# A change to a kernel

A Trainium2 kernel in raw Bass. Each change is traced through the code before it is run; then its result is given, and at the end why.

## The inputs

The reference program's inputs, by name, type and shape:

~~~text
r_dense_x: float32 [2048, 128]
ids: int32 [2048, 26]
tbl_0: float32 [1250, 128]
tbl_1: float32 [125000, 128]
tbl_2: float32 [1000, 128]
tbl_3: float32 [1000, 128]
tbl_4: float32 [12500, 128]
tbl_5: float32 [1250, 128]
tbl_6: float32 [12500, 128]
tbl_7: float32 [12500, 128]
tbl_8: float32 [1250, 128]
tbl_9: float32 [1250, 128]
tbl_10: float32 [12500, 128]
tbl_11: float32 [12500, 128]
tbl_12: float32 [1250, 128]
tbl_13: float32 [12500, 128]
tbl_14: float32 [1000, 128]
tbl_15: float32 [1000, 128]
tbl_16: float32 [12500, 128]
tbl_17: float32 [1000, 128]
tbl_18: float32 [12500, 128]
tbl_19: float32 [1250, 128]
tbl_20: float32 [1250, 128]
tbl_21: float32 [1250, 128]
tbl_22: float32 [1000, 128]
tbl_23: float32 [1000, 128]
tbl_24: float32 [1250, 128]
tbl_25: float32 [1000, 128]
W_top1: float32 [479, 512]
b_top1: float32 [512]
W_top2: float32 [512, 256]
b_top2: float32 [256]
W_top3: float32 [256, 1]
~~~

## The kernel

This version passes the check below.

~~~python
from contextlib import ExitStack
import numpy as np
import concourse.bass as bass
from concourse import mybir
F32 = mybir.dt.float32
F32R = mybir.dt.float32r
I32 = mybir.dt.int32
ALU = mybir.AluOpType
ACT = mybir.ActivationFunctionType
P = 128
D = 128
TABLES = 26
F = TABLES + 1
FPAD = 32
HID1, HID2 = 512, 256
HALF = 2 * P
KEPT = 6
CHUNKS, VROWS = 8, 125
PAIRS = KEPT // 2
GATHERED = TABLES - KEPT
TURN = 4
TURNS = GATHERED // TURN
ROWS_IN = 16 * TURN
Z_COLS = [(1, 8), (9, 6), (15, 6), (21, 6)]
Z_WIDTH = 8
GROUP = 4
BATCH = 8
BATCHES = P // GROUP // BATCH
RECTS = [(0, 2, 3, 5), (0, 5, 3, 8), (1, 0, 3, 11), (1, 3, 3, 14), (2, 0, 3, 18), (2, 3, 3, 20),
         (3, 0, 3, 24), (3, 3, 3, 26), (0, 0, 2, 2)]
RECT_AT = [sum(r[3] for r in RECTS[:n]) for n in range(len(RECTS))]
ZP_ROWS = [P, P, RECT_AT[-1], D]
ZP_CHUNKS = len(ZP_ROWS)
USES = 4 * TURNS + 2 * PAIRS
TURN_USE = [2, 8, 15, 21]
PAIR_USE = [[0, 1, 7], [13, 14, 20]]
MLP_OUTS = HID1 // P + HID2 // P + 1
def turn_use(i, r):
    return TURN_USE[r % 4] + USES * (r // 4)
def pair_use(a, p):
    return PAIR_USE[a % 2][p] + USES * (a // 2)
def bass_dlrm_tower(nc, dense_t, ids_gathered, ids_kept, gathered, kept, w1, b1, w2, b2, w3, out):
    B = ids_gathered.shape[0]
    LOOPS = B // P // 4
    with ExitStack() as ctx:
        def sb(name, shape, dt=F32):
            return ctx.enter_context(nc.sbuf_tensor(name, shape, dt))
        def pb(name, shape):
            return ctx.enter_context(nc.psum_tensor(name, shape, F32))
        def sem(name):
            return ctx.enter_context(nc.semaphore(name))
        ident = sb("ident", [P, P])
        nought, turnstile = sb("nought", [P, 1]), sb("turnstile", [P, 4])
        row_int, row_no = sb("row_int", [P, CHUNKS], I32), sb("row_no", [P, CHUNKS])
        table_hi = sb("table_hi", [VROWS, KEPT, CHUNKS, D], F32R)
        table_lo = sb("table_lo", [VROWS, KEPT, CHUNKS, D], F32R)
        ids_now = sb("ids_now", [P, 4, GATHERED], I32)
        rows = sb("rows", [P, 4, GATHERED, D])
        ids_row = sb("ids_row", [P, 2, KEPT, HALF], I32)
        hot = sb("hot", [P, 2, CHUNKS, HALF], F32R)
        stage = [sb(f"stage{i}", [P, KEPT + 1, HALF]) for i in range(2)]
        feat = [sb(f"feat{i}", [P, P, FPAD]) for i in range(2)]
        z = [sb(f"z{i}", [P, Z_WIDTH, HALF]) for i in range(2)]
        zp = [sb(f"zp{i}", [P, ZP_CHUNKS, HALF]) for i in range(2)]
        w1_sb = sb("w1_sb", [P, ZP_CHUNKS, HID1])
        w2_sb = sb("w2_sb", [P, HID1 // P, HID2])
        w3_sb = sb("w3_sb", [P, HID2 // P])
        b1_sb = sb("b1_sb", [P, HID1 // P])
        b2_sb = sb("b2_sb", [P, HID2 // P])
        hid1 = sb("hid1", [P, HID1 // P, HALF])
        hid2 = sb("hid2", [P, HID2 // P, HALF])
        y = sb("y", [1, HALF])
        ps_feat = [pb(f"ps_feat{i}", [P, 512]) for i in range(2)]
        ps_gram = [pb(f"ps_gram{i}", [P, BATCH, P]) for i in range(2)]
        ps_mlp = [pb(f"ps_mlp{i}", [P, 512]) for i in range(2)]
        constants_set = sem("constants_set")
        ident_ready = sem("ident_ready")
        row_no_ready = sem("row_no_ready")
        pads_ready = sem("pads_ready")
        weights_landed = sem("weights_landed")
        table_landed = [sem(f"table_landed{n}") for n in range(KEPT)]
        hi_ready, lo_ready = sem("hi_ready"), sem("lo_ready")
        ids_landed = [sem(f"ids_landed{r}") for r in range(4)]
        rows_landed = [[sem(f"rows_landed{r}_{n}") for n in range(TURNS)] for r in range(4)]
        passed = sem("passed")
        ids_row_landed = [sem(f"ids_row_landed{a}") for a in range(2)]
        dense_landed = [sem(f"dense_landed{a}") for a in range(2)]
        hot_built = sem("hot_built")
        hot_used = sem("hot_used")
        turned = sem("turned")
        emptied = [sem("emptied0"), sem("emptied1")]
        staged_used = sem("staged_used")
        gram_done = sem("gram_done")
        z_copied = [sem("z_copied0"), sem("z_copied1")]
        packed = [sem("packed0"), sem("packed1")]
        mlp_done = sem("mlp_done")
        mlp_copied = sem("mlp_copied")
        y_written = sem("y_written")
        y_free = sem("y_free")
        block = ctx.enter_context(nc.Block())
        PACK_IN = 16 * (len(RECTS) + 1)
        def lent(n):
            if n < 4:
                return z[n // 2][0:VROWS, 4 * (n % 2):4 * (n % 2 + 1), :].rearrange("p c d -> p (c d)")
            return rows[0:VROWS, 3, CHUNKS * (n - 4):CHUNKS * (n - 3), :].rearrange("p c d -> p (c d)")
        @block.sync
        def _(sp):
            def load_ids(at, r):
                sp.dma_start(ids_now[:, r, :], ids_gathered[bass.ds(at, P), :]).then_inc(ids_landed[r], 16)
            def load_half(at, a):
                sp.dma_start(ids_row[:, a, :, :], ids_kept[:, bass.ds(at, HALF)].partition_broadcast(P)
                             ).then_inc(ids_row_landed[a], 16)
            def load_dense(at, a):
                sp.dma_start(stage[a][:, KEPT, :], dense_t[:, bass.ds(at, HALF)]).then_inc(dense_landed[a], 16)
            def pack(i, a):
                for e in range(2):
                    sp.wait_ge(z_copied[e], BATCHES // 2 * (4 * i + 2 * a + 2))
                for (q, c, width, height), at in zip(RECTS, RECT_AT):
                    sp.dma_start(zp[a][at:at + height, 0:width, :],
                                 z[a][FPAD * q:FPAD * q + height, c:c + width, :]).then_inc(packed[a], 16)
                sp.dma_start(zp[a][:, ZP_CHUNKS - 1, :], dense_t[:, bass.ds((2 * i + a) * HALF, HALF)]
                             ).then_inc(packed[a], 16)
            def load_table(n):
                sp.dma_start(lent(n), kept[n].rearrange("(p c) d -> p (c d)", c=CHUNKS)
                             ).then_inc(table_landed[n], 16)
            load_ids(0, 0)
            for n in range(4):
                load_table(n)
            load_half(0, 0)
            for n in range(4, KEPT):
                load_table(n)
            load_ids(P, 1)
            load_dense(0, 0)
            load_half(HALF, 1)
            load_ids(2 * P, 2)
            load_dense(HALF, 1)
            load_ids(3 * P, 3)
            sp.dma_start(w1_sb[:], w1).then_inc(weights_landed, 16)
            sp.dma_start(w2_sb[:], w2.rearrange("(k p) m -> p k m", p=P)).then_inc(weights_landed, 16)
            sp.dma_start(w3_sb[:], w3).then_inc(weights_landed, 16)
            sp.dma_start(b1_sb[:], b1).then_inc(weights_landed, 16)
            sp.dma_start(b2_sb[:], b2).then_inc(y_free, 16)
            with sp.Fori(0, LOOPS - 1) as i:
                for a in range(2):
                    sp.wait_ge(hot_built, KEPT * (2 * i + a + 1))
                    load_half((2 * i + a + 2) * HALF, a)
                    for r in range(2 * a, 2 * a + 2):
                        for n in range(TURNS):
                            sp.wait_ge(rows_landed[r][n], ROWS_IN * (i + 1))
                        load_ids((4 * i + r + 4) * P, r)
                    sp.wait_ge(staged_used, 2 * (2 * i + a + 1))
                    load_dense((2 * i + a + 2) * HALF, a)
                    pack(i, a)
            pack(LOOPS - 1, 0)
            pack(LOOPS - 1, 1)
        @block.gpsimd
        def _(pool):
            def gather(i, r):
                pool.wait_ge(ids_landed[r], 16 * (i + 1))
                nc.gpsimd.tensor_tensor(turnstile[:, r:r + 1], nought[:], nought[:], ALU.add).then_inc(passed, 1)
                for n in range(TURNS):
                    for f in range(TURN * n, TURN * (n + 1)):
                        nc.gpsimd.indirect_dma_start(
                            rows[:, r, f, :], None, gathered[f],
                            bass.IndirectOffsetOnAxis(ap=ids_now[:, r, f:f + 1], axis=0),
                        ).then_inc(rows_landed[r][n], 16)
            nc.gpsimd.iota(row_int[:], [[1, CHUNKS]], base=0, channel_multiplier=CHUNKS).then_inc(row_no_ready, 1)
            pool.wait_ge(constants_set, 2)
            nc.gpsimd.affine_select(out=ident[:], in_=ident[:], compare_op=ALU.not_equal, fill=1.0, base=0,
                                    pattern=[[-1, P]], channel_multiplier=1).then_inc(ident_ready, 1)
            for r in range(4):
                if r == 3:
                    pool.wait_ge(hi_ready, KEPT)
                    pool.wait_ge(lo_ready, KEPT)
                gather(0, r)
            with pool.Fori(1, LOOPS) as i:
                for r in range(4):
                    pool.wait_ge(turned, TURNS * (4 * i + r - 3))
                    pool.wait_ge(passed, 4 * i + r)
                    gather(i, r)
        def emptied_before(use, i, bank):
            return USES // 2 * i + (use - bank + 1) // 2
        @block.tensor
        def _(pe):
            def bank_free(use, i):
                if use >= 2 or not isinstance(i, int) or i > 0:
                    pe.wait_ge(emptied[use % 2], emptied_before(use, i, use % 2))
            def turn(i, r):
                for n in range(TURNS):
                    use = turn_use(i, r) + n
                    pe.wait_ge(rows_landed[r % 4][n], ROWS_IN * (i + r // 4 + 1))
                    bank_free(use, i)
                    for k in range(TURN):
                        mm = nc.tensor.transpose(ps_feat[use % 2][:, k * P:(k + 1) * P],
                                                 rows[:, r % 4, TURN * n + k, :], ident[:])
                    mm.then_inc(turned, 1)
            def look_up(i, a, p):
                use = pair_use(a, p)
                bank_free(use, i)
                for k in range(2):
                    pe.wait_ge(hot_built, KEPT * (2 * i + a) + 2 * p + k + 1)
                    for c in range(CHUNKS):
                        for table in (table_hi, table_lo):
                            mm = nc.tensor.matmul(ps_feat[use % 2][:, k * HALF:(k + 1) * HALF],
                                                  table[:, 2 * p + k, c, :], hot[0:VROWS, k, c, :],
                                                  start=(c == 0 and table is table_hi),
                                                  stop=(c == CHUNKS - 1 and table is table_lo))
                    mm.then_inc(hot_used, 1)
            def products(i, r):
                for e in range(2):
                    pe.wait_ge(emptied[e], emptied_before(turn_use(i, r) + TURNS, i, e))
                pe.wait_ge(staged_used, 4 * i + r + 1)
                x = feat[r % 2]
                for m in range(BATCHES):
                    b = BATCHES * r + m
                    if b >= 2 or not isinstance(i, int) or i > 0:
                        pe.wait_ge(z_copied[b % 2], BATCHES * 2 * i + b // 2)
                    for c in range(BATCH):
                        s = GROUP * (BATCH * m + c)
                        mm = nc.tensor.matmul(
                            ps_gram[b % 2][:, c, 0:GROUP * F],
                            x[:, s:s + GROUP, :].rearrange("d s f -> d (s f)"),
                            x[:, s:s + GROUP, 0:F], start=True, stop=True)
                    mm.then_inc(gram_done, 1)
            def mlp(i, a):
                pe.wait_ge(packed[a], PACK_IN * (i + 1))
                u = MLP_OUTS * a
                base = MLP_OUTS * 2 * i
                for n in range(HID1 // P):
                    if n >= 2:
                        pe.wait_ge(mlp_copied, base + u + n - 1)
                    for c, height in enumerate(ZP_ROWS):
                        mm = nc.tensor.matmul(ps_mlp[(u + n) % 2][:, 0:HALF], w1_sb[0:height, c, n * P:(n + 1) * P],
                                              zp[a][0:height, c, :], start=(c == 0), stop=(c == ZP_CHUNKS - 1))
                    mm.then_inc(mlp_done, 1)
                u += HID1 // P
                pe.wait_ge(mlp_copied, base + u)
                for n in range(HID2 // P):
                    for c in range(HID1 // P):
                        mm = nc.tensor.matmul(ps_mlp[(u + n) % 2][:, 0:HALF], w2_sb[:, c, n * P:(n + 1) * P],
                                              hid1[:, c, :], start=(c == 0), stop=(c == HID1 // P - 1))
                    mm.then_inc(mlp_done, 1)
                u += HID2 // P
                pe.wait_ge(mlp_copied, base + u)
                for c in range(HID2 // P):
                    mm = nc.tensor.matmul(ps_mlp[u % 2][0:1, 0:HALF], w3_sb[:, c:c + 1], hid2[:, c, :],
                                          start=(c == 0), stop=(c == HID2 // P - 1))
                mm.then_inc(mlp_done, 1)
            pe.wait_ge(ident_ready, 1)
            pe.wait_ge(hi_ready, KEPT)
            pe.wait_ge(lo_ready, KEPT)
            look_up(0, 0, 0)
            look_up(0, 0, 1)
            turn(0, 0)
            look_up(0, 0, 2)
            turn(0, 1)
            look_up(0, 1, 0)
            products(0, 0)
            look_up(0, 1, 1)
            turn(0, 2)
            look_up(0, 1, 2)
            products(0, 1)
            pe.wait_ge(weights_landed, 16 * 4)
            with pe.Fori(0, LOOPS - 1) as i:
                turn(i, 3)
                look_up(i, 2, 0)
                products(i, 2)
                look_up(i, 2, 1)
                turn(i, 4)
                look_up(i, 2, 2)
                products(i, 3)
                mlp(i, 0)
                turn(i, 5)
                look_up(i, 3, 0)
                products(i, 4)
                look_up(i, 3, 1)
                turn(i, 6)
                look_up(i, 3, 2)
                products(i, 5)
                mlp(i, 1)
            last = LOOPS - 1
            products(last, 2)
            mlp(last, 0)
            turn(last, 3)
            products(last, 3)
            mlp(last, 1)
        def copy_turned(eng, copy, ns, i, r):
            for n in ns:
                use = turn_use(i, r) + n
                eng.wait_ge(turned, TURNS * (4 * i + r) + n + 1)
                copy(feat[r % 2][:, :, TURN * n:TURN * (n + 1)].rearrange("d s f -> d f s"),
                     ps_feat[use % 2][:].rearrange("d (f s) -> d f s", f=TURN)).then_inc(emptied[use % 2], 1)
        def copy_products(eng, copy, ms, i, r):
            for m in ms:
                b = BATCHES * r + m
                eng.wait_ge(gram_done, BATCHES * 4 * i + b + 1)
                s = P * (r % 2) + GROUP * BATCH * m
                for j in range(GROUP):
                    for q, (g, width) in enumerate(Z_COLS):
                        at = F * j + g
                        last = copy(
                            z[r // 2 % 2][FPAD * q:FPAD * (q + 1), 0:width, s + j:s + GROUP * BATCH:GROUP],
                            ps_gram[b % 2][FPAD * j:FPAD * (j + 1), :, at:at + width].rearrange("p b c -> p c b"))
                last.then_inc(z_copied[b % 2], 1)
        ACT_TURNS, DVE_TURNS = [0, 2, 4], [1, 3]
        ACT_BATCHES, DVE_BATCHES = [0, 2], [1, 3]
        @block.scalar
        def _(act):
            copy = nc.scalar.copy
            def stage_pair(i, a, p):
                use = pair_use(a, p)
                act.wait_ge(hot_used, KEPT * (2 * i + a) + 2 * p + 2)
                if a >= 2:
                    act.wait_ge(staged_used, 2 * (2 * i + a - 1))
                copy(stage[a % 2][:, 2 * p:2 * p + 2, :], ps_feat[use % 2][:].rearrange("d (f s) -> d f s", f=2)
                     ).then_inc(emptied[use % 2], 1)
            def mlp_results(i, a):
                u = MLP_OUTS * (2 * i + a)
                for n in range(HID1 // P):
                    act.wait_ge(mlp_done, u + n + 1)
                    nc.scalar.activation(hid1[:, n, :], ps_mlp[(MLP_OUTS * a + n) % 2][:, 0:HALF], ACT.Relu,
                                         bias=b1_sb[:, n:n + 1]).then_inc(mlp_copied, 1)
                v = HID1 // P
                for n in range(HID2 // P):
                    act.wait_ge(mlp_done, u + v + n + 1)
                    nc.scalar.activation(hid2[:, n, :], ps_mlp[(MLP_OUTS * a + v + n) % 2][:, 0:HALF], ACT.Relu,
                                         bias=b2_sb[:, n:n + 1]).then_inc(mlp_copied, 1)
                v += HID2 // P
                act.wait_ge(mlp_done, u + v + 1)
                act.wait_ge(y_free, 16 * (2 * i + a + 1))
                copy(y[:], ps_mlp[(MLP_OUTS * a + v) % 2][0:1, 0:HALF]).then_inc(mlp_copied, 1)
                act.wait_ge(mlp_copied, u + v + 1)
                act.dma_start(out[bass.ds((2 * i + a) * HALF, HALF), :].rearrange("b o -> o b"), y[:]
                              ).then_inc(y_free, 16)
            for n in range(KEPT):
                act.wait_ge(table_landed[n], 16)
                copy(table_hi[:, n, :, :].rearrange("p c d -> p (c d)"), lent(n)).then_inc(hi_ready, 1)
            act.wait_ge(lo_ready, KEPT)
            act.wait_ge(pads_ready, 2)
            stage_pair(0, 0, 0)
            stage_pair(0, 0, 1)
            copy_turned(act, copy, ACT_TURNS, 0, 0)
            stage_pair(0, 0, 2)
            copy_turned(act, copy, ACT_TURNS, 0, 1)
            stage_pair(0, 1, 0)
            copy_products(act, copy, ACT_BATCHES, 0, 0)
            stage_pair(0, 1, 1)
            copy_turned(act, copy, ACT_TURNS, 0, 2)
            stage_pair(0, 1, 2)
            copy_products(act, copy, ACT_BATCHES, 0, 1)
            act.wait_ge(weights_landed, 16 * 4)
            with act.Fori(0, LOOPS - 1) as i:
                copy_turned(act, copy, ACT_TURNS, i, 3)
                stage_pair(i, 2, 0)
                copy_products(act, copy, ACT_BATCHES, i, 2)
                stage_pair(i, 2, 1)
                copy_turned(act, copy, ACT_TURNS, i, 4)
                stage_pair(i, 2, 2)
                copy_products(act, copy, ACT_BATCHES, i, 3)
                mlp_results(i, 0)
                copy_turned(act, copy, ACT_TURNS, i, 5)
                stage_pair(i, 3, 0)
                copy_products(act, copy, ACT_BATCHES, i, 4)
                stage_pair(i, 3, 1)
                copy_turned(act, copy, ACT_TURNS, i, 6)
                stage_pair(i, 3, 2)
                copy_products(act, copy, ACT_BATCHES, i, 5)
                mlp_results(i, 1)
            last = LOOPS - 1
            copy_products(act, copy, ACT_BATCHES, last, 2)
            mlp_results(last, 0)
            copy_turned(act, copy, ACT_TURNS, last, 3)
            copy_products(act, copy, ACT_BATCHES, last, 3)
            mlp_results(last, 1)
            act.wait_ge(y_free, 16 * (2 * LOOPS + 1))
        @block.vector
        def _(dve):
            copy = nc.vector.tensor_copy
            def build_pair(i, a, p):
                if p == 0:
                    dve.wait_ge(ids_row_landed[a % 2], 16 * (i + a // 2 + 1))
                for k in range(2):
                    if a > 0 or p > 0:
                        dve.wait_ge(hot_used, KEPT * (2 * i + a) + 2 * (p - 1) + k + 1)
                    for c in range(CHUNKS):
                        op = nc.vector.tensor_scalar(hot[0:VROWS, k, c, :], ids_row[0:VROWS, a % 2, 2 * p + k, :],
                                                     row_no[0:VROWS, c:c + 1], None, ALU.is_equal)
                    op.then_inc(hot_built, 1)
            def take_staged(i, r):
                h = r // 2
                for e in range(2):
                    dve.wait_ge(emptied[e], emptied_before(pair_use(h, PAIRS - 1) + 1, i, e))
                dve.wait_ge(dense_landed[h % 2], 16 * (i + h // 2 + 1))
                copy(feat[r % 2][:, :, GATHERED:F].rearrange("d s f -> d f s"),
                     stage[h % 2][:, :, P * (r % 2):P * (r % 2) + P]).then_inc(staged_used, 1)
            nc.vector.memset(ident[:], 0.0).then_inc(constants_set, 1)
            nc.vector.memset(nought[:], 0.0).then_inc(constants_set, 1)
            for x in feat:
                nc.vector.memset(x[:, :, F:FPAD], 0.0).then_inc(pads_ready, 1)
            dve.wait_ge(row_no_ready, 1)
            copy(row_no[:], row_int[:]).then_inc(row_no_ready, 1)
            for n in range(KEPT):
                dve.wait_ge(hi_ready, n + 1)
                nc.vector.tensor_tensor(table_lo[:, n, :, :].rearrange("p c d -> p (c d)"), lent(n),
                                        table_hi[:, n, :, :].rearrange("p c d -> p (c d)").bitcast(F32),
                                        ALU.subtract).then_inc(lo_ready, 1)
            dve.wait_ge(row_no_ready, 2)
            build_pair(0, 0, 0)
            build_pair(0, 0, 1)
            build_pair(0, 0, 2)
            copy_turned(dve, copy, DVE_TURNS, 0, 0)
            take_staged(0, 0)
            build_pair(0, 1, 0)
            copy_turned(dve, copy, DVE_TURNS, 0, 1)
            take_staged(0, 1)
            build_pair(0, 1, 1)
            copy_products(dve, copy, DVE_BATCHES, 0, 0)
            build_pair(0, 1, 2)
            copy_turned(dve, copy, DVE_TURNS, 0, 2)
            take_staged(0, 2)
            copy_products(dve, copy, DVE_BATCHES, 0, 1)
            with dve.Fori(0, LOOPS - 1) as i:
                for a in (1, 2):
                    build_pair(i, a + 1, 0)
                    copy_turned(dve, copy, DVE_TURNS, i, 2 * a + 1)
                    take_staged(i, 2 * a + 1)
                    build_pair(i, a + 1, 1)
                    copy_products(dve, copy, DVE_BATCHES, i, 2 * a)
                    build_pair(i, a + 1, 2)
                    copy_turned(dve, copy, DVE_TURNS, i, 2 * a + 2)
                    take_staged(i, 2 * a + 2)
                    copy_products(dve, copy, DVE_BATCHES, i, 2 * a + 1)
            last = LOOPS - 1
            copy_products(dve, copy, DVE_BATCHES, last, 2)
            copy_turned(dve, copy, DVE_TURNS, last, 3)
            take_staged(last, 3)
            copy_products(dve, copy, DVE_BATCHES, last, 3)
def lay_out_w1(w1, order):
    w = np.zeros((P, ZP_CHUNKS, w1.shape[1]), w1.dtype)
    i, j = np.triu_indices(F, k=1)
    row = np.full((F, F), -1)
    row[i, j] = row[j, i] = np.arange(len(i))
    for (q, first, width, height), at in zip(RECTS, RECT_AT):
        for c in range(width):
            g = Z_COLS[q][0] + first + c
            n = min(g, height)
            w[at:at + n, c] = w1[row[order[:n], order[g]]]
    w[:, ZP_CHUNKS - 1] = w1[len(i):]
    return w
def kernel(**inputs):
    import concourse.bacc as bacc
    from concourse.bass_utils import run_bass_kernel_spmd
    x = {k: np.asarray(v) for k, v in inputs.items()}
    tables = [x[f"tbl_{f}"] for f in range(TABLES)]
    kept = [f for f in range(TABLES) if len(tables[f]) == CHUNKS * VROWS][:KEPT]
    gathered = [f for f in range(TABLES) if f not in kept]
    order = np.array(gathered + kept + [TABLES])
    arrays = {"in_dense_t": np.ascontiguousarray(x["r_dense_x"].T)}
    arrays["in_ids_gathered"] = np.ascontiguousarray(x["ids"][:, gathered])
    arrays["in_ids_kept"] = np.ascontiguousarray(x["ids"][:, kept].T)
    for f in range(TABLES):
        arrays[f"in_tbl_{f}"] = tables[f]
    arrays["in_w1"] = lay_out_w1(x["W_top1"], order)
    arrays["in_b1"] = np.ascontiguousarray(x["b_top1"].reshape(-1, P).T)
    arrays["in_w2"] = x["W_top2"]
    arrays["in_b2"] = np.ascontiguousarray(x["b_top2"].reshape(-1, P).T)
    arrays["in_w3"] = np.ascontiguousarray(x["W_top3"].reshape(-1, P).T)
    nc = bacc.Bacc("TRN2", target_bir_lowering=False, num_devices=1)
    aps = {k: nc.dram_tensor(k, a.shape, mybir.dt.from_np(a.dtype), kind="ExternalInput").ap()
           for k, a in arrays.items()}
    out = nc.dram_tensor("out_y", (x["ids"].shape[0], 1), F32, kind="ExternalOutput").ap()
    bass_dlrm_tower(nc, aps["in_dense_t"], aps["in_ids_gathered"], aps["in_ids_kept"],
                    [aps[f"in_tbl_{f}"] for f in gathered], [aps[f"in_tbl_{f}"] for f in kept],
                    aps["in_w1"], aps["in_b1"], aps["in_w2"], aps["in_b2"], aps["in_w3"], out)
    r = run_bass_kernel_spmd(nc, [arrays], core_ids=[0])
    return r.results[0]["out_y"]
~~~

## The check

Each version is built for the chip and then run in the instruction-level simulator with its race detector on. The run must end, and the outputs must be finite and agree with the reference within bounds. A version can fail by a data race, a semaphore race, a deadlock, NaN or inf, wrong values, a read of memory that it has not written, or a refusal by the build. The simulator fills memory that was never written with NaN and refuses most reads of bytes that still belong to an earlier tile.

## Change 1, to the kernel above

~~~diff
--- before.py
+++ after.py
@@ -206,12 +206,13 @@
                                                   start=(c == 0 and table is table_hi),
                                                   stop=(c == CHUNKS - 1 and table is table_lo))
                     mm.then_inc(hot_used, 1)
-            def products(i, r):
-                for e in range(2):
-                    pe.wait_ge(emptied[e], emptied_before(turn_use(i, r) + TURNS, i, e))
-                pe.wait_ge(staged_used, 4 * i + r + 1)
+            def products(i, r, ms):
+                if ms[0] == 0:
+                    for e in range(2):
+                        pe.wait_ge(emptied[e], emptied_before(turn_use(i, r) + TURNS, i, e))
+                    pe.wait_ge(staged_used, 4 * i + r + 1)
                 x = feat[r % 2]
-                for m in range(BATCHES):
+                for m in ms:
                     b = BATCHES * r + m
                     if b >= 2 or not isinstance(i, int) or i > 0:
                         pe.wait_ge(z_copied[b % 2], BATCHES * 2 * i + b // 2)
@@ -222,30 +223,53 @@
                             x[:, s:s + GROUP, :].rearrange("d s f -> d (s f)"),
                             x[:, s:s + GROUP, 0:F], start=True, stop=True)
                     mm.then_inc(gram_done, 1)
-            def mlp(i, a):
-                pe.wait_ge(packed[a], PACK_IN * (i + 1))
-                u = MLP_OUTS * a
-                base = MLP_OUTS * 2 * i
-                for n in range(HID1 // P):
-                    if n >= 2:
-                        pe.wait_ge(mlp_copied, base + u + n - 1)
+            def layer1(i, a, ns):
+                u = MLP_OUTS * (a % 2)
+                if ns[0] == 0:
+                    pe.wait_ge(packed[a % 2], PACK_IN * (i + a // 2 + 1))
+                for n in ns:
+                    if n >= 1:
+                        pe.wait_ge(mlp_copied, MLP_OUTS * (2 * i + a) + n - 1)
                     for c, height in enumerate(ZP_ROWS):
                         mm = nc.tensor.matmul(ps_mlp[(u + n) % 2][:, 0:HALF], w1_sb[0:height, c, n * P:(n + 1) * P],
-                                              zp[a][0:height, c, :], start=(c == 0), stop=(c == ZP_CHUNKS - 1))
+                                              zp[a % 2][0:height, c, :], start=(c == 0), stop=(c == ZP_CHUNKS - 1))
                     mm.then_inc(mlp_done, 1)
-                u += HID1 // P
-                pe.wait_ge(mlp_copied, base + u)
+            def layer2(i, a):
+                u = MLP_OUTS * (a % 2) + HID1 // P
+                pe.wait_ge(mlp_copied, MLP_OUTS * (2 * i + a) + HID1 // P)
                 for n in range(HID2 // P):
                     for c in range(HID1 // P):
                         mm = nc.tensor.matmul(ps_mlp[(u + n) % 2][:, 0:HALF], w2_sb[:, c, n * P:(n + 1) * P],
                                               hid1[:, c, :], start=(c == 0), stop=(c == HID1 // P - 1))
                     mm.then_inc(mlp_done, 1)
-                u += HID2 // P
-                pe.wait_ge(mlp_copied, base + u)
+            def layer3(i, a):
+                u = MLP_OUTS * (a % 2) + MLP_OUTS - 1
+                pe.wait_ge(mlp_copied, MLP_OUTS * (2 * i + a) + MLP_OUTS - 1)
                 for c in range(HID2 // P):
                     mm = nc.tensor.matmul(ps_mlp[u % 2][0:1, 0:HALF], w3_sb[:, c:c + 1], hid2[:, c, :],
                                           start=(c == 0), stop=(c == HID2 // P - 1))
                 mm.then_inc(mlp_done, 1)
+            def half(i, a, before, after):
+                turn(i, 2 * a + 1)
+                products(i, 2 * a, [0, 1])
+                if after:
+                    look_up(i, a + 1, 0)
+                products(i, 2 * a, [2, 3])
+                if before:
+                    layer1(i, a - 1, [0, 1])
+                if after:
+                    look_up(i, a + 1, 1)
+                    turn(i, 2 * a + 2)
+                if before:
+                    layer1(i, a - 1, [2, 3])
+                products(i, 2 * a + 1, [0, 1])
+                if after:
+                    look_up(i, a + 1, 2)
+                if before:
+                    layer2(i, a - 1)
+                products(i, 2 * a + 1, [2, 3])
+                if before:
+                    layer3(i, a - 1)
             pe.wait_ge(ident_ready, 1)
             pe.wait_ge(hi_ready, KEPT)
             pe.wait_ge(lo_ready, KEPT)
@@ -253,43 +277,16 @@
             look_up(0, 0, 1)
             turn(0, 0)
             look_up(0, 0, 2)
-            turn(0, 1)
-            look_up(0, 1, 0)
-            products(0, 0)
-            look_up(0, 1, 1)
-            turn(0, 2)
-            look_up(0, 1, 2)
-            products(0, 1)
+            half(0, 0, False, True)
             pe.wait_ge(weights_landed, 16 * 4)
             with pe.Fori(0, LOOPS - 1) as i:
-                turn(i, 3)
-                look_up(i, 2, 0)
-                products(i, 2)
-                look_up(i, 2, 1)
-                turn(i, 4)
-                look_up(i, 2, 2)
-                products(i, 3)
-                mlp(i, 0)
-                turn(i, 5)
-                look_up(i, 3, 0)
-                products(i, 4)
-                look_up(i, 3, 1)
-                turn(i, 6)
-                look_up(i, 3, 2)
-                products(i, 5)
-                mlp(i, 1)
+                half(i, 1, True, True)
+                half(i, 2, True, True)
             last = LOOPS - 1
-            products(last, 2)
-            mlp(last, 0)
-            turn(last, 3)
-            products(last, 3)
-            mlp(last, 1)
-        def copy_turned(eng, copy, ns, i, r):
-            for n in ns:
-                use = turn_use(i, r) + n
-                eng.wait_ge(turned, TURNS * (4 * i + r) + n + 1)
-                copy(feat[r % 2][:, :, TURN * n:TURN * (n + 1)].rearrange("d s f -> d f s"),
-                     ps_feat[use % 2][:].rearrange("d (f s) -> d f s", f=TURN)).then_inc(emptied[use % 2], 1)
+            half(last, 1, True, False)
+            layer1(last, 1, [0, 1, 2, 3])
+            layer2(last, 1)
+            layer3(last, 1)
         def copy_products(eng, copy, ms, i, r):
             for m in ms:
                 b = BATCHES * r + m
@@ -302,8 +299,6 @@
                             z[r // 2 % 2][FPAD * q:FPAD * (q + 1), 0:width, s + j:s + GROUP * BATCH:GROUP],
                             ps_gram[b % 2][FPAD * j:FPAD * (j + 1), :, at:at + width].rearrange("p b c -> p c b"))
                 last.then_inc(z_copied[b % 2], 1)
-        ACT_TURNS, DVE_TURNS = [0, 2, 4], [1, 3]
-        ACT_BATCHES, DVE_BATCHES = [0, 2], [1, 3]
         @block.scalar
         def _(act):
             copy = nc.scalar.copy
@@ -314,24 +309,46 @@
                     act.wait_ge(staged_used, 2 * (2 * i + a - 1))
                 copy(stage[a % 2][:, 2 * p:2 * p + 2, :], ps_feat[use % 2][:].rearrange("d (f s) -> d f s", f=2)
                      ).then_inc(emptied[use % 2], 1)
-            def mlp_results(i, a):
-                u = MLP_OUTS * (2 * i + a)
-                for n in range(HID1 // P):
-                    act.wait_ge(mlp_done, u + n + 1)
-                    nc.scalar.activation(hid1[:, n, :], ps_mlp[(MLP_OUTS * a + n) % 2][:, 0:HALF], ACT.Relu,
-                                         bias=b1_sb[:, n:n + 1]).then_inc(mlp_copied, 1)
-                v = HID1 // P
-                for n in range(HID2 // P):
-                    act.wait_ge(mlp_done, u + v + n + 1)
-                    nc.scalar.activation(hid2[:, n, :], ps_mlp[(MLP_OUTS * a + v + n) % 2][:, 0:HALF], ACT.Relu,
-                                         bias=b2_sb[:, n:n + 1]).then_inc(mlp_copied, 1)
-                v += HID2 // P
-                act.wait_ge(mlp_done, u + v + 1)
+            def copy_turned(i, r):
+                for n in range(TURNS):
+                    use = turn_use(i, r) + n
+                    act.wait_ge(turned, TURNS * (4 * i + r) + n + 1)
+                    copy(feat[r % 2][:, :, TURN * n:TURN * (n + 1)].rearrange("d s f -> d f s"),
+                         ps_feat[use % 2][:].rearrange("d (f s) -> d f s", f=TURN)).then_inc(emptied[use % 2], 1)
+            def results(i, a, layer, ns):
+                hid, bias, first = [(hid1, b1_sb, 0), (hid2, b2_sb, HID1 // P)][layer - 1]
+                for n in ns:
+                    act.wait_ge(mlp_done, MLP_OUTS * (2 * i + a) + first + n + 1)
+                    nc.scalar.activation(hid[:, n, :], ps_mlp[(MLP_OUTS * (a % 2) + first + n) % 2][:, 0:HALF],
+                                         ACT.Relu, bias=bias[:, n:n + 1]).then_inc(mlp_copied, 1)
+            def store_y(i, a):
+                act.wait_ge(mlp_done, MLP_OUTS * (2 * i + a + 1))
                 act.wait_ge(y_free, 16 * (2 * i + a + 1))
-                copy(y[:], ps_mlp[(MLP_OUTS * a + v) % 2][0:1, 0:HALF]).then_inc(mlp_copied, 1)
-                act.wait_ge(mlp_copied, u + v + 1)
+                copy(y[:], ps_mlp[(MLP_OUTS * (a % 2) + MLP_OUTS - 1) % 2][0:1, 0:HALF]).then_inc(mlp_copied, 1)
+                act.wait_ge(mlp_copied, MLP_OUTS * (2 * i + a + 1))
                 act.dma_start(out[bass.ds((2 * i + a) * HALF, HALF), :].rearrange("b o -> o b"), y[:]
                               ).then_inc(y_free, 16)
+            def half(i, a, before, after):
+                copy_turned(i, 2 * a + 1)
+                copy_products(act, copy, [0], i, 2 * a)
+                if after:
+                    stage_pair(i, a + 1, 0)
+                copy_products(act, copy, [2], i, 2 * a)
+                if before:
+                    results(i, a - 1, 1, [0, 1])
+                if after:
+                    stage_pair(i, a + 1, 1)
+                    copy_turned(i, 2 * a + 2)
+                if before:
+                    results(i, a - 1, 1, [2, 3])
+                copy_products(act, copy, [0], i, 2 * a + 1)
+                if after:
+                    stage_pair(i, a + 1, 2)
+                if before:
+                    results(i, a - 1, 2, [0, 1])
+                copy_products(act, copy, [2], i, 2 * a + 1)
+                if before:
+                    store_y(i, a - 1)
             for n in range(KEPT):
                 act.wait_ge(table_landed[n], 16)
                 copy(table_hi[:, n, :, :].rearrange("p c d -> p (c d)"), lent(n)).then_inc(hi_ready, 1)
@@ -339,39 +356,18 @@
             act.wait_ge(pads_ready, 2)
             stage_pair(0, 0, 0)
             stage_pair(0, 0, 1)
-            copy_turned(act, copy, ACT_TURNS, 0, 0)
+            copy_turned(0, 0)
             stage_pair(0, 0, 2)
-            copy_turned(act, copy, ACT_TURNS, 0, 1)
-            stage_pair(0, 1, 0)
-            copy_products(act, copy, ACT_BATCHES, 0, 0)
-            stage_pair(0, 1, 1)
-            copy_turned(act, copy, ACT_TURNS, 0, 2)
-            stage_pair(0, 1, 2)
-            copy_products(act, copy, ACT_BATCHES, 0, 1)
+            half(0, 0, False, True)
             act.wait_ge(weights_landed, 16 * 4)
             with act.Fori(0, LOOPS - 1) as i:
-                copy_turned(act, copy, ACT_TURNS, i, 3)
-                stage_pair(i, 2, 0)
-                copy_products(act, copy, ACT_BATCHES, i, 2)
-                stage_pair(i, 2, 1)
-                copy_turned(act, copy, ACT_TURNS, i, 4)
-                stage_pair(i, 2, 2)
-                copy_products(act, copy, ACT_BATCHES, i, 3)
-                mlp_results(i, 0)
-                copy_turned(act, copy, ACT_TURNS, i, 5)
-                stage_pair(i, 3, 0)
-                copy_products(act, copy, ACT_BATCHES, i, 4)
-                stage_pair(i, 3, 1)
-                copy_turned(act, copy, ACT_TURNS, i, 6)
-                stage_pair(i, 3, 2)
-                copy_products(act, copy, ACT_BATCHES, i, 5)
-                mlp_results(i, 1)
+                half(i, 1, True, True)
+                half(i, 2, True, True)
             last = LOOPS - 1
-            copy_products(act, copy, ACT_BATCHES, last, 2)
-            mlp_results(last, 0)
-            copy_turned(act, copy, ACT_TURNS, last, 3)
-            copy_products(act, copy, ACT_BATCHES, last, 3)
-            mlp_results(last, 1)
+            half(last, 1, True, False)
+            results(last, 1, 1, [0, 1, 2, 3])
+            results(last, 1, 2, [0, 1])
+            store_y(last, 1)
             act.wait_ge(y_free, 16 * (2 * LOOPS + 1))
         @block.vector
         def _(dve):
@@ -393,6 +389,20 @@
                 dve.wait_ge(dense_landed[h % 2], 16 * (i + h // 2 + 1))
                 copy(feat[r % 2][:, :, GATHERED:F].rearrange("d s f -> d f s"),
                      stage[h % 2][:, :, P * (r % 2):P * (r % 2) + P]).then_inc(staged_used, 1)
+            def half(i, a, after):
+                take_staged(i, 2 * a + 1)
+                if after:
+                    build_pair(i, a + 1, 0)
+                copy_products(dve, copy, [1], i, 2 * a)
+                if after:
+                    build_pair(i, a + 1, 1)
+                copy_products(dve, copy, [3], i, 2 * a)
+                if after:
+                    build_pair(i, a + 1, 2)
+                copy_products(dve, copy, [1], i, 2 * a + 1)
+                if after:
+                    take_staged(i, 2 * a + 2)
+                copy_products(dve, copy, [3], i, 2 * a + 1)
             nc.vector.memset(ident[:], 0.0).then_inc(constants_set, 1)
             nc.vector.memset(nought[:], 0.0).then_inc(constants_set, 1)
             for x in feat:
@@ -408,33 +418,12 @@
             build_pair(0, 0, 0)
             build_pair(0, 0, 1)
             build_pair(0, 0, 2)
-            copy_turned(dve, copy, DVE_TURNS, 0, 0)
             take_staged(0, 0)
-            build_pair(0, 1, 0)
-            copy_turned(dve, copy, DVE_TURNS, 0, 1)
-            take_staged(0, 1)
-            build_pair(0, 1, 1)
-            copy_products(dve, copy, DVE_BATCHES, 0, 0)
-            build_pair(0, 1, 2)
-            copy_turned(dve, copy, DVE_TURNS, 0, 2)
-            take_staged(0, 2)
-            copy_products(dve, copy, DVE_BATCHES, 0, 1)
+            half(0, 0, True)
             with dve.Fori(0, LOOPS - 1) as i:
-                for a in (1, 2):
-                    build_pair(i, a + 1, 0)
-                    copy_turned(dve, copy, DVE_TURNS, i, 2 * a + 1)
-                    take_staged(i, 2 * a + 1)
-                    build_pair(i, a + 1, 1)
-                    copy_products(dve, copy, DVE_BATCHES, i, 2 * a)
-                    build_pair(i, a + 1, 2)
-                    copy_turned(dve, copy, DVE_TURNS, i, 2 * a + 2)
-                    take_staged(i, 2 * a + 2)
-                    copy_products(dve, copy, DVE_BATCHES, i, 2 * a + 1)
-            last = LOOPS - 1
-            copy_products(dve, copy, DVE_BATCHES, last, 2)
-            copy_turned(dve, copy, DVE_TURNS, last, 3)
-            take_staged(last, 3)
-            copy_products(dve, copy, DVE_BATCHES, last, 3)
+                half(i, 1, True)
+                half(i, 2, True)
+            half(LOOPS - 1, 1, False)
 def lay_out_w1(w1, order):
     w = np.zeros((P, ZP_CHUNKS, w1.shape[1]), w1.dtype)
     i, j = np.triu_indices(F, k=1)
~~~

### Trace

1. Hunks in the diff's order.
 - PE `products` takes `ms`; its `emptied` and `staged_used` waits run only when `ms[0] == 0` (`feat`, `ps_gram`).
 - PE `mlp` becomes `layer1`, `layer2`, `layer3` (`ps_mlp`, `zp`, `hid1`, `hid2`, `packed`, `mlp_copied`, `mlp_done`); the copy wait now starts at `n >= 1`.
 - PE `half(i, a, before, after)` interleaves turns, look-ups, products and the MLP of `a - 1`; prologue, loop and tail are rewritten.
 - The shared `copy_turned` and the constants `ACT_TURNS` to `DVE_BATCHES` go. ACT copies all five turns.
 - ACT gets `results`, `store_y` and `half`.
 - DVE loses its turned copies and gets `half`, with `take_staged` moved.

2. `ps_feat` use numbers. PE issues look_up(0,0,0)=0, (0,0,1)=1, turn 0 = 2..6, look_up(0,0,2)=7. `half(0,0)` then gives turn 1 = 8..12, look_up(0,1,0)=13, (0,1,1)=14, turn 2 = 15..19, look_up(0,1,2)=20. `half(i,1)` gives 21..25, 26, 27, 28..32, 33, and `half(i,2)` gives 34..38, 39, 40, 41..45, 46. The next trip's turn 3 is 21+26=47. The order is gapless, and ACT empties in it. Use 22 waits for emptied[0] ≥ 23//2 = 11, which is uses 0..20 even, so use 20 has been emptied.

3. Does a turned copy overwrite `feat` under `products`? Turn 2a+2 (feat[0]) comes after both parts of products 2a on PE, and turn 2a+1 (feat[1]) after products 2a-1 of the previous half. The Trainium skill's TensorE page says matmuls complete in program order, so ACT's wait on `turned` covers the earlier reads.

4. `take_staged` also writes feat columns 20..26, and DVE no longer waits on `turned`. For r=3 its own wait reaches only use 20, look_up(0,1,2), while products(0,1,[2,3]) comes later on PE. The suspicion is a write under those reads. In DVE order, however, the preceding instruction group is `copy_products(dve, copy, [3], i, 2 * a + 1)` of the half before, which waits gram_done ≥ 8, and that is all of products 1. For r=2a+2, `copy_products(dve, copy, [3], i, 2 * a)` stands earlier in the same half. Both parities are held by gram_done.

5. Reads of feat: products r waits for emptied through turn r. For r=0 the counts are 4 and 3 (uses 0..6), and staged_used ≥ 1 is added. All five turned copies are inside those counts whichever engine made them. The [2,3] part follows on the same queue, and no write to that buffer falls between. The pads are memset on DVE before `take_staged`, and ACT waits pads_ready.

6. `stage`: stage_pair(i,2,·) waits staged_used ≥ 4i+2, stage_pair(i,3,·) ≥ 4i+4. These are takes 0,1 and 2,3. `take_staged` waits the third pair's emptying: r=4 needs 17 and 17, uses 0..33. `load_dense` keeps its wait.

7. `ps_gram`: b=8 waits z_copied[0] ≥ 8i+4. After r=0,1 ACT has added 4 and DVE 4 on the other semaphore. b=14 waits 7, from ACT's [0] of r=3. Even batches stay with ACT, odd with DVE.

8. `z` reuse: r=4 writes z[0], read by pack(i,0). Its gram_done follows layer1(i,0,[0,1]) on PE, which waits packed[0] ≥ PACK_IN·(i+1). r=2 of trip i+1 writes z[1], after layer1(i,1) in `half(i,2)`. `zp[0]` is rewritten by pack(i+1,0), which waits for the copies of r=4,5. Those products follow all of layer1(i,0). `zp[1]` is rewritten once r=3 of the next trip is copied, after layer1(i,1). No gap is left.

9. `ps_mlp`: let A = 2i+a, output g = 7A+n. Bank parity is g%2, since 14i is even. Output g needs g-1 copies. n=1 waits 7A, n=2 waits 7A+1, n=3 waits 7A+2, exactly that. n=0 needs 7A-1; layer3 of A-1 had waited 7(A-1)+6 = 7A-1. layer2 waits 7A+4 (needs up to 7A+4 for n=1), layer3 7A+6 (needs 7A+5). At i=0, a=0 the n=1 wait is for 0 and passes.

10. `hid1` is rewritten only after mlp_done of layer1(A), behind layer2(A-1) on PE; `hid2` likewise behind layer3(A-1). The activations write `mlp_copied` in index order. `y` waits y_free ≥ 16(A+1), and the store waits mlp_copied ≥ 7(A+1).

11. `b2_sb`: its load increments y_free, while layer 2's first activation waits on no y_free value. What orders it? The chain is mlp_done, layer1, then packed[0] ≥ 160, whose ten DMAs are issued on SP after the b2 load and share its engines. The skill's DMA page makes each increment a strongly ordered write behind every earlier write of that SDMA engine. The b2 load has 128 partitions, so 16 engines; rectangles on few engines get immediate increments, but the dense DMA of 128 partitions covers all 16 and the full count needs it. The chain is intact in the new order.

12. Can the queues lock? Prologue half: DVE take 1 needs stage_pair(0,0,2), already issued. build(1,0) waits hot_used 5,6 from look_up(0,0,2). DVE [1] waits gram_done 2. PE look_up(0,1,0) needs hot_built 8. build(1,1) waits hot_used 7,8; DVE [3] waits gram_done 4; build(1,2) waits 9,10. PE b=5 needs z_copied[1] ≥ 2, from that [3]. b=7 needs 3, from DVE [1] of r=1, which stands before take 2. Take 2 needs look_up(0,1,2), which PE issues before b=6. All advance.

13. Middle trip, half(i,1). PE: turn 3, P2[0,1], look-up, P2[2,3], layer1[0,1], look-up, turn 4, layer1[2,3], P3[0,1], look-up, layer2, P3[2,3], layer3. ACT's `half` has the same sequence. layer1 n=1 needs store_y of the previous half, ACT's last item there. layer2 needs results [2,3], placed before ACT's [0] of r=3. SP's pack(i,0) needs staged_used 4i+2 and z_copied 8i+4, both earlier. Turn 4 needs gather(i+1,0), whose ids were loaded before pack(i,0). Take 4 needs the dense load, also before pack. half(i,2): pack(i,1) needs staged_used 4i+4 and the r=3 copies, all from half(i,1).

14. Last: half(last,1,True,False) keeps turn 3, products 2 and 3, and MLP 0; then layer1..3 for a=1 match ACT's results and store_y. pack(last,0) waits copies of r=0,1 made in the loop's final half. layer1 n=1 needs 7(2·last+1), from store_y(last,0). Final y_free 16(2·LOOPS+1) matches 1+2·LOOPS increments.

15. Build matters: no buffer grows; ACT reads PSUM and writes fp32 SBUF as before. The removed names are not referenced, and `a` in `results` and `layer1` is only 0 or 1.

16. Nothing found fails. The riskiest access is the DVE write of `take_staged(i, 2 * a + 1)` into `feat[1]` without a `turned` wait; it is closed by gram_done in `copy_products(dve, copy, [3], i, 2 * a + 1)` of the previous half. The forecast is a pass.

Verdict before the run: it passes the check (chance of passing: 90 in 100).

### Result

The version passed the check.

## Why change 1 passed

A near version deadlocked:

~~~text
DeadlockException: Deadlock detected!
simulate(): machine quiescent with 52 timeline(s) still parked — deadlock:
  core 0 I-1882: parked on SemWait { wait: SyncWait { sync_type: semaphore, id: 150, ant_name: Some("z_copied1"), wait_mode: sem_ge_imm, wait_value: Some(28), wait_reg: None }, receive_overhead_ns: 29 }
  core 0 I-212: parked on SemWait { wait: SyncWait { sync_type: semaphore, id: 150, ant_name: Some("z_copied1"), wait_mode: sem_ge_imm, wait_value: Some(28), wait_reg: None }, receive_overhead_ns: 0 }
[cut]
~~~

From that version to this one:

~~~diff
--- before.py
+++ after.py
@@ -229,5 +229,5 @@
                     pe.wait_ge(packed[a % 2], PACK_IN * (i + a // 2 + 1))
                 for n in ns:
-                    if n >= 2:
+                    if n >= 1:
                         pe.wait_ge(mlp_copied, MLP_OUTS * (2 * i + a) + n - 1)
                     for c, height in enumerate(ZP_ROWS):
@@ -392,4 +392,6 @@
             def half(i, a, after):
                 take_staged(i, 2 * a + 1)
+                if after:
+                    build_pair(i, a + 1, 0)
                 copy_products(dve, copy, [1], i, 2 * a)
                 if after:
@@ -401,5 +403,4 @@
                 if after:
                     take_staged(i, 2 * a + 2)
-                    build_pair(i, a + 2, 0)
                 copy_products(dve, copy, [3], i, 2 * a + 1)
             nc.vector.memset(ident[:], 0.0).then_inc(constants_set, 1)
@@ -419,5 +420,4 @@
             build_pair(0, 0, 2)
             take_staged(0, 0)
-            build_pair(0, 1, 0)
             half(0, 0, True)
             with dve.Fori(0, LOOPS - 1) as i:
~~~

The easiest break is running DVE's one-hot building too far ahead of SP's id loads. `build_pair` with `p == 0` waits `ids_row_landed[a % 2]` for `16 * (i + a // 2 + 1)`. SP loads each side once before its loop and once per trip of `Fori(0, LOOPS - 1)`, so each side ends at 16·LOOPS. Here `build_pair(i, a + 1, 0)` stands under `if after:` in its own half. The highest demand is 16(i+2) at i = LOOPS-2, which is exactly 16·LOOPS.

The near version put `build_pair(i, a + 2, 0)` in `half`, ahead of `copy_products(dve, copy, [3], i, 2 * a + 1)`. In `half(i, 2, True)` it asks side 0 for 16(i+3), and on the last trip that is 16(LOOPS+1), which no load supplies. DVE stops before that trip's final odd copy. `z_copied1` should reach 4 + 8·3 = 28 after three trips (LOOPS = 4, inferred from the value) and stays at 27. Two places ask for 28: `pack(last, 0)` and PE's b = 9 in `products(last, 2)`. They are likely the two printed waits; the DVE wait is not in the printed part. The rule comes from the code: a wait needs an increment that is really issued.

On a chip. No chip run of this version is shown, and a pass in the simulator leaves that open.

The trace in hindsight. The outcome is right, and steps 4, 9 and 12 to 14 carry most of it: feature reuse, output banks and queue order. Step 9 also covers `if n >= 1:`. In the tail, `layer1(last, 1, [0, 1, 2, 3])` directly follows `layer3(last, 0)`, so without the n = 1 wait nothing would hold output 7A+1 off the bank of 7A-1; that race is not run, since the near version stopped earlier. The gap is in steps 12 to 14: they count `hot_used`, `hot_built` and the gather ids but never `ids_row_landed`, whose supply of 16·LOOPS is met exactly. The pass settles that wait and the queue order in the simulator.

To carry over. When a change moves a consumer's prefetch across halves of a software-pipelined loop, total the producer's increments, prologue plus trips, and compare them with the highest value the consumer waits for on the last trip.
